# A change to a kernel

A Trainium2 kernel in raw Bass. Each change is traced through the code before it is run; then its result is given, and at the end why.

## The kernel

This version passes the check below. Parts that the changes do not touch are left out, as marked.

~~~python
from contextlib import ExitStack
import concourse.bass as bass
from concourse import mybir
F32 = mybir.dt.float32
BF16 = mybir.dt.bfloat16
F16 = mybir.dt.float16
I32 = mybir.dt.int32
ALU = mybir.AluOpType
ACT = mybir.ActivationFunctionType
AX = mybir.AxisListType.X
P = 128
TWO_PI = 6.283185307179586
TWO_PI_HI = 6.28125
TWO_PI_LO = TWO_PI - TWO_PI_HI
ROUND = 1.5 * 2.0 ** 23
PI_BELOW = 3.1415925
W_SCALE = 64.0
LN_EPS = 1e-5
SUM_TOL = 1e-5
TOP = 48
PIECES = 12
NEWTON_MAX = 28
LOWEST = -3.0e38
class Ring:
    def __init__(self, per_pass):
        self.n, self.per_pass, self.passes = 0, per_pass, 0
    def take(self):
        n = self.n
        self.n += 1
        return n % 2, n, n + self.passes * self.per_pass if self.per_pass else n
def build_kernel(nc, x, ctx_in, Wq, bq, Wk, bk, Wv, bv, Wo, bo, theta, phi, theta_noise, phi_noise, out):
    B, L, D = x.shape
    N = ctx_in.shape[3]
    H = 16
    DH = D // H
    DC = D // P
    G = H // DC
    NC = -(-N // P)
    LAST = N - (NC - 1) * P
    HALF = N // 2
    TH = NC // 2 * L
    SCALE = float(DH) ** -0.5
    NCAND = 8 * PIECES
    cuts = [N * i // PIECES for i in range(PIECES + 1)]
    USES = H + 1 + NC // 2 + 2 + 1 + 1 + DC
    assert D == DC * P and H == DC * G and N == 2 * HALF and NC % 2 == 0 and USES % 2 == 0
    es = ExitStack()
    with es:
        def sb(name, shape, dt=F32):
            return es.enter_context(nc.sbuf_tensor(name, shape, dt))
        def sem(name):
            return es.enter_context(nc.semaphore(name))
# ... lines 53 to 60 left out
        S = sb("S", [P, H, NC * P])
# ... lines 62 to 69 left out
        bo_b = sb("bo_b", [L, D])
        xq, xr, xn, x1, x2n, att = (sb(n, [L, D]) for n in ("xq", "xr", "xn", "x1", "x2n", "att"))
        sq = sb("sq", [L, 2, D])
        cand = sb("cand", [L, G, NCAND])
        top = sb("top", [L, G, TOP])
        topz, csum, gk = (sb(n, [L, G, TOP]) for n in ("topz", "csum", "gk"))
        chain0, inv_k = sb("chain0", [L, G, TOP]), sb("inv_k", [L, G, TOP])
        g_max = sb("g_max", [L, G])
        neg_tau = sb("neg_tau", [L, H])
        row_sum = sb("row_sum", [L, H])
        flag = sb("flag", [L, 2 * G])
        bit, flag_bits = sb("bit", [1, 2 * G]), sb("flag_bits", [1, 2 * G])
        flag_code, flag_i = sb("flag_code", [1, 1]), sb("flag_i", [1, 1], I32)
        again = sb("again", [P, 32])
        againT = sb("againT", [P, 32])
        again_m = sb("again_m", [P, 1])
        again_i = sb("again_i", [P, 1], I32)
        count, inv_count, new_sum, delta = (sb(n, [L, 1]) for n in ("count", "inv_count", "new_sum", "delta"))
        eps_t = sb("eps_t", [L, 1])
        eps_c = eps_t[:, :]
        scratch = cand[:, :, :].rearrange("p g n -> p (g n)").bitcast(BF16)[:, 0:N]
        st1, mv1, sd1 = sb("st1", [L, 6]), sb("mv1", [L, 2]), sb("sd1", [L, 2])
        st2, mv2, sd2 = sb("st2", [L, 6]), sb("mv2", [L, 2]), sb("sd2", [L, 2])
        work = es.enter_context(nc.psum_tensor("work", [P, 2, 2, 512], F32))
        tps = es.enter_context(nc.psum_tensor("tps", [P, 2, 512], F32))
        mix_bank = es.enter_context(nc.psum_tensor("mix_bank", [P, 512], F32))
        flag_bank = es.enter_context(nc.psum_tensor("flag_bank", [P, 512], F32))
        mix_ps, flag_ps = mix_bank[:, 0:L], flag_bank[0:1, 0:2 * G]
# ... lines 98 to 102 left out
        dve_const, angle_step = sem("dve_const"), sem("angle_step")
# ... lines 104 to 110 left out
        s_ready, tau_ready, relu_done = sem("s_ready"), sem("tau_ready"), sem("relu_done")
        flag_ready, flag_sum, verified = sem("flag_ready"), sem("flag_sum"), sem("verified")
        pT_full, pT_ready, mix_full, mix_read = (sem(n) for n in ("pT_full", "pT_ready", "mix_full", "mix_read"))
        att_ready, x1_ready, res_ready = (sem(n) for n in ("att_ready", "x1_ready", "res_ready"))
        find, tau_step, check_step, fix = sem("find"), sem("tau_step"), sem("check_step"), sem("fix")
        scores_seen = sem("scores_seen")
        ln1_stat, ln1_sd, ln1_step, xn_ready = (sem(n) for n in ("ln1_stat", "ln1_sd", "ln1_step", "xn_ready"))
        ln2_stat, ln2_sd, ln2_step, x2n_ready = (sem(n) for n in ("ln2_stat", "ln2_sd", "ln2_step", "x2n_ready"))
        x2T_ready, sq_ready, sqsum_ready, root_ready, y_ready = (
            sem(n) for n in ("x2T_ready", "sq_ready", "sqsum_ready", "root_ready", "y_ready"))
        block = es.enter_context(nc.Block())
        def passes(eng, one_pass, ring=None):
            one_pass(0, True, False)
            if ring:
                ring.passes = 0
                start = ring.n
            with eng.Fori(1, B - 1) as b:
                if ring:
                    ring.passes = b - 1
                one_pass(b, False, False)
            if ring:
                ring.passes = 0
                assert ring.n - start == ring.per_pass
                ring.n = start + (B - 2) * ring.per_pass
            one_pass(B - 1, False, True)
        @block.sync
        def _(sp):
            def load_ctx(b):
                sp.wait_ge(ctx_lo_ready, NC // 2 * b)
                sp.dma_start(ctxT_f[:, :, :],
                             ctx_in[bass.ds(b, 1), :, :, :].rearrange("a p c n -> p (a c) n")).then_inc(in_ctx, 16)
            def load_x(buf, b, done):
                sp.dma_start(buf[:, :], x[bass.ds(b, 1), :, :].rearrange("a l d -> l (a d)")).then_inc(done, 16)
            def weight(dst, src, done):
                sp.dma_start(dst, src.rearrange("(c p) n -> p c n", p=P)).then_inc(done, 16)
            load_x(xq, 0, in_xq)
            sp.dma_start(ctxT_f[:, :, :],
                         ctx_in[0:1, :, :, :].rearrange("a p c n -> p (a c) n")).then_inc(in_ctx, 16)
            for dst, src in ((bq_c, bq), (bk_c, bk), (bv_c, bv)):
                sp.dma_start(dst[:, :], src.rearrange("(m p) -> p m", p=P),
                             allow_slow_non_contiguous=True).then_inc(in_bias, 16)
            sp.dma_start(bo_b[:, :], bo.rearrange("(a n) -> a n", a=1).broadcast_to([L, D])).then_inc(in_bias, 16)
            weight(wq[:, :, :], Wq, in_wq)
            weight(S[:, 0:DC, 0:D], Wk, in_wk)
            weight(S[:, DC:2 * DC, 0:D], Wv, in_wv)
            weight(wcos[:, :, :], theta, in_angle)
            weight(v[:, 0:DC, :], theta_noise, in_angle)
            weight(wsin[:, :, :], phi, in_angle)
            weight(wo[:, :, :], Wo, in_wo)
            sp.wait_ge(xn_ready, 1)
            load_x(xq, 1, in_xq)
            sp.wait_ge(angle_step, 1)
            weight(v[:, 0:DC, :], phi_noise, in_angle)
            def one_pass(b, first, last):
                if not last:
                    if not first:
                        sp.wait_ge(xn_ready, b + 1)
                        load_x(xq, b + 1, in_xq)
                    load_ctx(b + 1)
                if first:
                    load_x(xr, 0, in_xr)
                else:
                    sp.wait_ge(x1_ready, b)
                    load_x(xr, b, in_xr)
                if not first:
                    store(b - 1)
                    sp.wait_ge(stored, 16 * b)
                    sp.sem_inc(store_seen, 1)
            def store(b):
                sp.wait_ge(y_ready, b + 1)
                sp.dma_start(out[bass.ds(b, 1), :, :].rearrange("a l d -> l (a d)"), att[:, :]).then_inc(stored, 16)
            passes(sp, one_pass)
            store(B - 1)
            sp.wait_ge(stored, 16 * B)
# ... lines 185 to 236 left out
            def residual(b):
                pool.wait_ge(in_xr, 16 * (b + 1))
                pool.tensor_tensor(xr[:, :], xr[:, :], bo_b[:, :], ALU.add).then_inc(res_ready, 1)
                pool.wait_ge(res_ready, b + 1)
            prepare(0)
            def one_pass(b, first, last):
                if not last:
                    prepare(b + 1)
                residual(b)
            passes(pool, one_pass)
        @block.tensor
        def _(pe):
            ring = Ring(USES)
            def take():
                return work[:, ring.take()[0], :, :]
            def transpose_x(src, psum):
                for c in range(DC):
                    last = nc.tensor.transpose(psum[:, c * L:(c + 1) * L], src[:, c * P:(c + 1) * P], ident[0:L, 0:L])
                return last
# ... lines 256 to 260 left out
            def project(psum, lhs, w):
                for c in range(DC):
                    last = nc.tensor.matmul(psum, lhs(c), w(c), start=(c == 0), stop=(c == DC - 1))
                return last
            def q_of(b, half, sem_before, value):
                pe.wait_ge(xT_ready, b + 1)
                pe.wait_ge(sem_before, value)
                buf = take()
                for m in (2 * half, 2 * half + 1):
                    last = project(buf[:, 0, m * L:(m + 1) * L],
                                   lambda c: wq[:, c, m * P:(m + 1) * P], lambda c: xT[:, c, :])
                last.then_inc(work_full, 1)
            def k_of(b, m, sem_before, value):
                if m == 0:
                    pe.wait_ge(ctx_lo_ready, NC // 2 * (b + 1))
                pe.wait_ge(sem_before, value)
                buf = take()
                for half in range(2):
                    last = project2(buf[:, half, 0:HALF], lambda c, i: wk2[:, i, c, m * P:(m + 1) * P],
                                    lambda c, j: ctxT2[:, j, c, half * HALF:(half + 1) * HALF])
                last.then_inc(work_full, 1)
            def v_of(b, i, last_pass):
                if i == 0:
                    pe.wait_ge(s_ready, H * (b + 1))
                elif i == 1 and last_pass:
                    pe.wait_ge(att_ready, b)
                elif i == 1:
                    pe.wait_ge(xT_ready, b + 2)
                else:
                    pe.wait_ge(v_ready, NC // 2 * b + i - 1)
                buf = take()
                for j in range(2):
                    kc = 2 * i + j
                    last = project2(buf[:, j, :], lambda c, i: ctxT2[:, i, c, kc * P:(kc + 1) * P],
                                    lambda c, j: wv2[:, j, c, :])
                last.then_inc(work_full, 1)
            def scores(b, h):
                if h % G == 0:
                    pe.wait_ge(k_lo_ready, DC * b + h // G + 1)
                if h < 2:
                    pe.wait_ge(k_f_ready, DC * (b + 1) - 1 + h)
                else:
                    pe.wait_ge(s_ready, H * b + h - 1)
                buf = take()
                for half in range(2):
                    for n, (i, j) in enumerate(((0, 0), (0, 1), (1, 0))):
                        last = nc.tensor.matmul(buf[0:L, half, 0:HALF], qz2[:, i, h // G, h % G, :],
                                                kT2[:, j, h // G, half * HALF:(half + 1) * HALF],
                                                start=(n == 0), stop=(n == 2))
                last.then_inc(work_full, 1)
            def transpose_p(b, g, j):
                if j == 0:
                    pe.wait_ge(verified, 2 * b + g // 2 + 1)
                h = G * g + j
                for half in range(2):
                    if j > 0:
                        pe.wait_ge(pT_ready, 2 * (H * b + h) + half - 1)
                    for c in range(NC // 2):
                        kc = half * NC // 2 + c
                        last = nc.tensor.transpose(tps[:, half, c * L:(c + 1) * L],
                                                   S[0:L, h, kc * P:(kc + 1) * P], ident[0:L, 0:L])
                    last.then_inc(pT_full, 1)
            def mix(b, g):
                pe.wait_ge(pT_ready, 2 * (H * b + G * (g + 1)))
                if g == 0:
                    pe.wait_ge(v_ready, NC // 2 * (b + 1))
                else:
                    pe.wait_ge(mix_read, DC * b + g)
                for kc in range(NC):
                    for j in range(G):
                        h = G * g + j
                        last = nc.tensor.matmul(mix_ps[DH * j:DH * (j + 1), :], v[:, kc, DH * h:DH * (h + 1)],
                                                pT[:, j, kc * L:(kc + 1) * L],
                                                start=(kc == 0), stop=(kc == NC - 1))
                last.then_inc(mix_full, 1)
            def sum_flags(b, part):
                pe.wait_ge(flag_ready, 2 * b + part + 1)
                nc.tensor.matmul(flag_ps, ones[0:L, :], flag[:, :], start=True, stop=True).then_inc(flag_sum, 1)
            def o_part(b, c, buf):
                pe.wait_ge(mix_read, DC * b + c + 1)
                return nc.tensor.matmul(buf[0:L, 0, :], aT[:, c, :], wo[:, c, :], start=(c == 0), stop=(c == DC - 1))
            def o_of(b, buf):
                return [o_part(b, c, buf) for c in range(DC)][-1]
            def xT_of(b, buf):
                pe.wait_ge(xn_ready, b + 1)
                return transpose_x(xn, buf[:, 1, :])
            def x2T_of(b, sem_before, value):
                pe.wait_ge(sem_before, value)
                pe.wait_ge(x2n_ready, b + 1)
                transpose_x(x2n, take()[:, 0, :]).then_inc(work_full, 1)
# ... lines 351 to 367 left out
            def one_pass(b, first, last):
                pe.wait_ge(qz_ready, 2 * G * (b + 1))
                for g in range(DC):
                    for j in range(G):
                        if not first:
                            transpose_p(b - 1, g, j)
                        scores(b, G * g + j)
                        if g == 0 and j == 0 and not first:
                            sum_flags(b - 1, 1)
                    if not first:
                        mix(b - 1, g)
                pe.wait_ge(s_ready, H * (b + 1) - 1)
                buf = take()
                if first:
                    pe.wait_ge(in_wo, 16)
                else:
                    end = o_of(b - 1, buf)
                if not last:
                    end = xT_of(b + 1, buf)
                end.then_inc(work_full, 1)
                for i in range(NC // 2):
                    v_of(b, i, last)
                if not last:
                    q_of(b + 1, 0, v_ready, NC // 2 * b + 2)
                    q_of(b + 1, 1, v_ready, NC // 2 * b + 3)
                if first:
                    k_of(b + 1, 0, q_raw_ready, 2 * (b + 1) + 1)
                    k_of(b + 1, 1, q_raw_ready, 2 * (b + 1) + 2)
                    k_of(b + 1, 2, k_f_ready, DC * (b + 1) + 1)
                    k_of(b + 1, 3, k_f_ready, DC * (b + 1) + 2)
                    sum_flags(b, 0)
                else:
                    if last:
                        x2T_of(b - 1, v_ready, NC // 2 * b + 2)
                    else:
                        x2T_of(b - 1, q_raw_ready, 2 * (b + 1) + 1)
                        k_of(b + 1, 0, q_raw_ready, 2 * (b + 1) + 2)
                    pe.wait_ge(ffn_w, 2)
                    ffn_of(b - 1, v_ready, NC // 2 * (b + 1))
                    sum_flags(b, 0)
                    if not last:
                        k_of(b + 1, 1, k_f_ready, DC * (b + 1) + 1)
                        k_of(b + 1, 2, sq_ready, b)
                        k_of(b + 1, 3, k_f_ready, DC * (b + 1) + 2)
# ... lines 412 to 427 left out
        def _(act):
            ring = Ring(USES)
            def empty():
                slot, n, count_now = ring.take()
                act.wait_ge(work_full, count_now + 1)
                return work[:, slot, :, :]
            def at_start(b):
                return isinstance(b, int) and b == 0
            def copy(dst, src, **kw):
                return nc.scalar.activation(dst, src, ACT.Copy, **kw)
            def q_of(b, half):
                ms = slice(2 * half, 2 * half + 2)
                copy(q_raw[:, ms, :], empty()[:, 0, 2 * half * L:2 * (half + 1) * L].rearrange("p (m l) -> p m l", m=2),
                     scale=SCALE).then_inc(q_raw_ready, 1)
            def ctxT_of(b, i):
                if i == 0:
                    act.wait_ge(in_ctx, 16 * (b + 1))
                at = slice(2 * i * P, min(2 * (i + 1) * P, N))
                copy(ctxT2[:, 0, :, at], ctxT_f[:, :, at]).then_inc(ctx_hi_ready, 1)
            def k_of(b, m):
                src = empty()
                for part, dst in enumerate((kT2[:, 0, m, :], k_f[:, m % 2, :])):
                    if part == 1 and (m > 1 or not at_start(b)):
                        act.wait_ge(k_lo_ready, DC * b + m - 1)
                    last = nc.scalar.activation(dst.rearrange("p (a n) -> p a n", a=2), src[:, :, 0:HALF],
                                                ACT.Identity, bias=bk_c[:, m:m + 1], scale=1.0 / W_SCALE)
                last.then_inc(k_f_ready, 1)
            def v_of(b, i):
                copy(v[:, 2 * i:2 * i + 2, :], empty()[:, :, :], scale=1.0 / W_SCALE).then_inc(v_ready, 1)
            def s_of(b, h):
                copy(S[0:L, h, 0:N].rearrange("p (a n) -> p a n", a=2),
                     empty()[0:L, :, 0:HALF]).then_inc(s_ready, 1)
            def relu(b, h):
                if h % G == 0:
                    act.wait_ge(tau_ready, DC * b + h // G + 1)
                nc.scalar.activation(S[0:L, h, 0:N], S[0:L, h, 0:N], ACT.Relu, bias=neg_tau[:, h:h + 1],
                                     accum_out=row_sum[:, h:h + 1]).then_inc(relu_done, 1)
            def pT_of(b, g, j):
                if g > 0:
                    act.wait_ge(mix_full, DC * b + g)
                for half in range(2):
                    act.wait_ge(pT_full, 2 * (H * b + G * g + j) + half + 1)
                    copy(pT[:, j, half * TH:(half + 1) * TH], tps[:, half, 0:TH]).then_inc(pT_ready, 1)
            def mix_of(b, g):
                act.wait_ge(mix_full, DC * b + g + 1)
                nc.scalar.activation(aT[:, g, :], mix_ps, ACT.Identity, bias=bv_c[:, g:g + 1]).then_inc(mix_read, 1)
            def ln_sd(b, mv, sd, stat, done):
                act.wait_ge(stat, b + 1)
                nc.scalar.activation(sd[:, 0:1], mv[:, 1:2], ACT.Sqrt, bias=eps_c).then_inc(done, 1)
            def squares(b):
                nc.scalar.activation(sq[:, :, :], empty()[0:L, :, :], ACT.Square).then_inc(sq_ready, 1)
            def root(b):
                act.wait_ge(sqsum_ready, b + 1)
                nc.scalar.activation(sq[:, 0, :], sq[:, 1, :], ACT.Sqrt).then_inc(root_ready, 1)
            def x2T_of(b):
                copy(x2T[:, :, :], empty()[:, 0, 0:DC * L].rearrange("p (m l) -> p m l", m=DC))\
                    .then_inc(x2T_ready, 1)
            def sines(i, buf):
                act.wait_ge(angle_ready, i + 1)
                nc.scalar.activation(buf[:, :, :], buf[:, :, :], ACT.Sin).then_inc(ffn_w, 1)
# ... lines 488 to 495 left out
            ln_sd(1, mv1, sd1, ln1_stat, ln1_sd)
            act.wait_ge(in_bias, 64)
            for m in range(DC):
                k_of(0, m)
            def one_pass(b, first, last):
                if first:
                    act.wait_ge(split_ready, 2)
                for g in range(DC):
                    for j in range(G):
                        if not first:
                            pT_of(b - 1, g, j)
                        s_of(b, G * g + j)
                        if g == 0 and j == 0 and not first and not last:
                            ln_sd(b + 1, mv1, sd1, ln1_stat, ln1_sd)
                        if g == DC - 1 and not first:
                            relu(b, j)
                    if not first:
                        mix_of(b - 1, g)
                src = empty()
                if not first:
                    if last:
                        act.wait_ge(stored, 16 * (b - 1))
                    copy(att[:, :], src[0:L, 0, :]).then_inc(att_ready, 1)
                if not last:
                    copy(xT[:, :, :], src[:, 1, 0:DC * L].rearrange("p (m l) -> p m l", m=DC)).then_inc(xT_ready, 1)
                if first:
                    act.wait_ge(angle_step, 9)
                for i in range(NC // 2):
                    if not first:
                        relu(b, G + i)
                    v_of(b, i)
                    if not last:
                        ctxT_of(b + 1, i)
                    if first:
                        relu(b, i)
                    if i == 1 and first:
                        sines(0, wcos)
                        sines(1, wsin)
                if first:
                    relu(b, G - 1)
                    q_of(b + 1, 0)
                    q_of(b + 1, 1)
                    for m in range(DC):
                        k_of(b + 1, m)
                        relu(b, G + m)
                    for h in range(2 * G, H):
                        relu(b, h)
                else:
                    ln_sd(b - 1, mv2, sd2, ln2_stat, ln2_sd)
                    relu(b, 2 * G - 1)
                    if not last:
                        q_of(b + 1, 0)
                        q_of(b + 1, 1)
                    relu(b, 2 * G)
                    x2T_of(b - 1)
                    relu(b, 2 * G + 1)
                    if not last:
                        k_of(b + 1, 0)
                    relu(b, 2 * G + 2)
                    relu(b, 2 * G + 3)
                    squares(b - 1)
                    root(b - 1)
                    for m in range(1, DC):
                        relu(b, 3 * G + m - 1)
                        if m == DC - 1:
                            relu(b, 3 * G + m)
                        if not last:
                            k_of(b + 1, m)
            passes(act, one_pass, ring)
            b = B - 1
            for g in range(DC):
                for j in range(G):
                    pT_of(b, g, j)
                mix_of(b, g)
            act.wait_ge(stored, 16 * (B - 1))
            copy(att[:, :], empty()[0:L, 0, :]).then_inc(att_ready, 1)
            ln_sd(b, mv2, sd2, ln2_stat, ln2_sd)
            x2T_of(b)
            squares(b)
            root(b)
        @block.vector
        def _(dve):
            FIND = G + G * (2 * TOP // 8 - 1)
            def layer_norm(b, src, in_wait, stats, mv, sd, dst, stat, sd_done, step, done):
                dve.sem_clear(step)
                in_wait()
                nc.vector.bn_stats(stats[:, :], src[:, :]).then_inc(step, 1)
                dve.wait_ge(step, 1)
                nc.vector.bn_aggr(mv[:, :], stats[:, :]).then_inc(stat, 1)
                dve.wait_ge(sd_done, b + 1)
                nc.vector.reciprocal(sd[:, 1:2], sd[:, 0:1]).then_inc(step, 1)
                dve.wait_ge(step, 2)
                nc.vector.tensor_scalar(dst[:, :], src[:, :], mv[:, 0:1], sd[:, 1:2],
                                        ALU.subtract, ALU.mult).then_inc(done, 1)
            def ln1(b):
                layer_norm(b, xq, lambda: dve.wait_ge(in_xq, 16 * (b + 1)), st1, mv1, sd1, xn,
                           ln1_stat, ln1_sd, ln1_step, xn_ready)
            def thresholds(b, g):
                base = step = 0
                dve.wait_ge(s_ready, H * b + G * (g + 1))
                dve.sem_inc(scores_seen, 1)
                dve.sem_clear(find)
                dve.sem_clear(tau_step)
                for j in range(G):
                    h = G * g + j
                    for i in range(PIECES):
                        last = nc.vector.max(cand[:, j, 8 * i:8 * i + 8], S[0:L, h, cuts[i]:cuts[i + 1]])
                    last.then_inc(find, 1)
                n = G
                for r in range(TOP // 8):
                    for j in range(G):
                        dve.wait_ge(find, base + n - G + j + 1)
                        nc.vector.max(top[:, j, 8 * r:8 * r + 8], cand[:, j, :]).then_inc(find, 1)
                    n += G
                    if r < TOP // 8 - 1:
                        for j in range(G):
                            dve.wait_ge(find, base + n - G + j + 1)
                            nc.vector.match_replace(cand[:, j, :], top[:, j, 8 * r:8 * r + 8], cand[:, j, :],
                                                    LOWEST).then_inc(find, 1)
                        n += G
                assert n == FIND
                dve.wait_ge(find, base + FIND)
                nc.vector.tensor_tensor(topz[:, :, :], top[:, :, :], top[:, :, 0:1].broadcast_to([L, G, TOP]),
                                        ALU.subtract).then_inc(tau_step, 1)
                dve.wait_ge(tau_step, step + 1)
                flat = lambda t: t[:, :, :].rearrange("p g k -> p (g k)")
                nc.vector.tensor_tensor_scan(flat(csum), flat(chain0), flat(topz), 0.0,
                                             ALU.mult, ALU.add).then_inc(tau_step, 1)
                dve.wait_ge(tau_step, step + 2)
                nc.vector.scalar_tensor_tensor(flat(gk), flat(csum), -1.0, flat(inv_k),
                                               ALU.add, ALU.mult).then_inc(tau_step, 1)
                dve.wait_ge(tau_step, step + 3)
                nc.vector.reduce_max(g_max[:, :], gk[:, :, :], AX).then_inc(tau_step, 1)
                dve.wait_ge(tau_step, step + 4)
                nc.vector.scalar_tensor_tensor(neg_tau[:, G * g:G * (g + 1)], g_max[:, :], -1.0, top[:, :, 0],
                                               ALU.mult, ALU.subtract).then_inc(tau_ready, 1)
            def newton(h, n, total):
                p = S[0:L, h, 0:N]
                nc.vector.tensor_scalar(scratch[:, :], p, 0.0, None, ALU.is_gt, ALU.add,
                                        accum_out=count[:, :]).then_inc(fix, 1)
                dve.wait_ge(fix, n + 1)
                nc.vector.reciprocal(inv_count[:, :], count[:, :]).then_inc(fix, 1)
                dve.wait_ge(fix, n + 2)
                nc.vector.scalar_tensor_tensor(delta[:, :], total, -1.0, inv_count[:, :],
                                               ALU.add, ALU.mult).then_inc(fix, 1)
                dve.wait_ge(fix, n + 3)
                nc.vector.tensor_scalar(delta[:, :], delta[:, :], 0.0, None, ALU.max).then_inc(fix, 1)
                dve.wait_ge(fix, n + 4)
                nc.vector.scalar_tensor_tensor(p, p, delta[:, :], chain0[:, 0, 0:1].broadcast_to([L, N]),
                                               ALU.subtract, ALU.max, accum_out=new_sum[:, :]).then_inc(fix, 1)
                dve.wait_ge(fix, n + 5)
                return n + 5
            def refine(h):
                dve.sem_clear(fix)
                n = newton(h, 0, row_sum[:, h:h + 1])
                n = newton(h, n, new_sum[:, :])
                nc.vector.tensor_scalar(again[0:L, 0:1], new_sum[:, :], 1.0 + SUM_TOL, None, ALU.is_gt).then_inc(fix, 1)
                dve.wait_ge(fix, n + 1)
                nc.vector.transpose(againT[:, :], again[:, :]).then_inc(fix, 1)
                dve.wait_ge(fix, n + 2)
                nc.vector.reduce_max(again_m[:, :], againT[:, :], AX).then_inc(fix, 1)
                dve.wait_ge(fix, n + 3)
                nc.vector.tensor_copy(again_i[:, :], again_m[:, :]).then_inc(fix, 1)
                dve.wait_ge(fix, n + 4)
                left = [dve.value_load(again_i[32 * q:32 * q + 1, 0:1], min_val=0, max_val=1) for q in range(P // 32)]
                with dve.If(left[0] + left[1] + left[2] + left[3] > 0):
                    with dve.Fori(0, NEWTON_MAX) as _:
                        dve.sem_clear(fix)
                        newton(h, 0, new_sum[:, :])
            def mark(b, part):
                dve.wait_ge(relu_done, H * b + 2 * G * (part + 1))
                nc.vector.tensor_scalar(flag[:, :], row_sum[:, 2 * G * part:2 * G * (part + 1)], 1.0 + SUM_TOL, None,
                                        ALU.is_gt).then_inc(flag_ready, 1)
            def settle(b, part):
                dve.sem_clear(check_step)
                dve.wait_ge(flag_sum, 2 * b + part + 1)
                nc.vector.tensor_scalar(flag_bits[:, :], flag_ps, 0.5, None, ALU.is_gt).then_inc(check_step, 1)
                dve.wait_ge(check_step, 1)
                nc.vector.scalar_tensor_tensor(flag_bits[:, :], flag_bits[:, :], 1.0, bit[:, :], ALU.mult, ALU.mult,
                                               accum_out=flag_code[:, :]).then_inc(check_step, 1)
                dve.wait_ge(check_step, 2)
                nc.vector.tensor_copy(flag_i[:, :], flag_code[:, :]).then_inc(check_step, 1)
                dve.wait_ge(check_step, 3)
                todo = dve.value_load(flag_i[0:1, 0:1], min_val=0, max_val=2 ** (2 * G) - 1)
                with dve.If(todo > 0):
                    for n in range(2 * G):
                        with dve.If((todo >> n) & 1 > 0):
                            refine(2 * G * part + n)
                dve.sem_inc(verified, 1)
            def tail1(b):
                def x1_of():
                    dve.wait_ge(att_ready, b + 1)
                    dve.wait_ge(res_ready, b + 1)
                    nc.vector.tensor_tensor(x1[:, :], att[:, :], xr[:, :], ALU.add).then_inc(x1_ready, 1)
                    dve.wait_ge(x1_ready, b + 1)
                layer_norm(b, x1, x1_of, st2, mv2, sd2, x2n, ln2_stat, ln2_sd, ln2_step, x2n_ready)
            def sum_squares(b):
                dve.wait_ge(sq_ready, b + 1)
                nc.vector.tensor_tensor(sq[:, 1, :], sq[:, 0, :], sq[:, 1, :], ALU.add).then_inc(sqsum_ready, 1)
            def tail2(b):
                dve.wait_ge(root_ready, b + 1)
                nc.vector.tensor_tensor(att[:, :], x1[:, :], sq[:, 0, :], ALU.add).then_inc(y_ready, 1)
            def angles(i, w, shift):
                n = [4 * i]
                turns = pT[:, :, :].rearrange("p g n -> p (g n)")[:, 0:DC * D].rearrange("p (c n) -> p c n", c=DC)
                def link(ins):
                    ins.then_inc(angle_step, 1)
                    n[0] += 1
                    dve.wait_ge(angle_step, n[0])
                n[0] = 8 * i
                link(nc.vector.tensor_tensor(w[:, :, :], w[:, :, :], v[:, 0:DC, :], ALU.add))
                link(nc.vector.tensor_scalar(turns, w[:, :, :], shift, 1.0 / TWO_PI, ALU.add, ALU.mult))
                link(nc.vector.tensor_scalar(turns, turns, ROUND, None, ALU.add))
                link(nc.vector.tensor_scalar(turns, turns, ROUND, None, ALU.subtract))
                link(nc.vector.scalar_tensor_tensor(w[:, :, :], turns, -TWO_PI_HI, w[:, :, :], ALU.mult, ALU.add))
                link(nc.vector.scalar_tensor_tensor(w[:, :, :], turns, -TWO_PI_LO, w[:, :, :], ALU.mult, ALU.add))
                link(nc.vector.tensor_scalar(w[:, :, :], w[:, :, :], shift, PI_BELOW, ALU.add, ALU.min))
                link(nc.vector.tensor_scalar(w[:, :, :], w[:, :, :], -PI_BELOW, None, ALU.max))
                dve.sem_inc(angle_ready, 1)
            nc.vector.memset(chain0[:, :, 1:TOP], 1.0)
            nc.vector.memset(chain0[:, :, 0:1], 0.0)
            nc.vector.memset(again[:, :], 0.0)
            for n in range(2 * G):
                nc.vector.memset(bit[:, n:n + 1], float(2 ** n))
            for k in range(TOP):
                last = nc.vector.memset(inv_k[:, :, k:k + 1], 1.0 / (k + 1))
            last.then_inc(dve_const, 1)
            nc.vector.memset(eps_c, LN_EPS).then_inc(dve_const, 2)
            dve.wait_ge(dve_const, 3)
            ln1(0)
            for n, (w2, heads, loaded) in enumerate(((wk2, slice(0, DC), in_wk), (wv2, slice(DC, 2 * DC), in_wv))):
                dve.wait_ge(loaded, 16)
                nc.vector.tensor_scalar(w2[:, 0, :, :], S[:, heads, 0:D], W_SCALE, None,
                                        ALU.mult).then_inc(weight_step, 1)
                dve.wait_ge(weight_step, n + 1)
                nc.vector.scalar_tensor_tensor(w2[:, 1, :, :], S[:, heads, 0:D], W_SCALE, w2[:, 0, :, :],
                                               ALU.mult, ALU.subtract).then_inc(split_ready, 1)
            ln1(1)
            dve.wait_ge(in_angle, 48)
            angles(0, wcos, TWO_PI / 4)
            dve.wait_ge(in_angle, 64)
            angles(1, wsin, 0.0)
            def one_pass(b, first, last):
                if not first:
                    mark(b - 1, 1)
                if not first and not last:
                    ln1(b + 1)
                if not first:
                    settle(b - 1, 1)
                thresholds(b, 0)
                thresholds(b, 1)
                thresholds(b, 2)
                if not first:
                    tail1(b - 1)
                mark(b, 0)
                thresholds(b, 3)
                if not first:
                    sum_squares(b - 1)
                settle(b, 0)
                if not first:
                    tail2(b - 1)
# ... lines 757 to 762 left out
_INS = ["x", "ctx_1024", "L0_xattn_Wq", "L0_xattn_bq", "L0_xattn_Wk", "L0_xattn_bk", "L0_xattn_Wv", "L0_xattn_bv",
        "L0_xattn_Wo", "L0_xattn_bo", "L0_ffn_theta", "L0_ffn_phi", "L0_ffn_theta_noise", "L0_ffn_phi_noise"]
def kernel(**inputs):
# ... lines 766 to 770 left out
    for name in _INS:
# ... lines 772 to 776 left out
        args.append(nc.dram_tensor(f"in_{name}", a.shape, mybir.dt.from_np(a.dtype), kind="ExternalInput").ap())
    args.append(nc.dram_tensor("out_y", inputs["x"].shape, F32, kind="ExternalOutput").ap())
# ... lines 779 to 782 left out
~~~

## The check

Each version is built for the chip and then run in the instruction-level simulator with its race detector on. The run must end, and the outputs must be finite and agree with the reference within bounds. A version can fail by a data race, a semaphore race, a deadlock, NaN or inf, wrong values, a read of memory that it has not written, or a refusal by the build. The simulator fills memory that was never written with NaN and refuses most reads of bytes that still belong to an earlier tile.

## Change 1, to the kernel above

~~~diff
--- before.py
+++ after.py
@@ -17,10 +17,9 @@
 W_SCALE = 64.0
 LN_EPS = 1e-5
 SUM_TOL = 1e-5
-TOP = 48
 PIECES = 12
+RANKS = (3, 5, 8, 8)
 NEWTON_MAX = 28
-LOWEST = -3.0e38
 class Ring:
     def __init__(self, per_pass):
         self.n, self.per_pass, self.passes = 0, per_pass, 0
@@ -70,16 +69,14 @@
         bo_b = sb("bo_b", [L, D])
         xq, xr, xn, x1, x2n, att = (sb(n, [L, D]) for n in ("xq", "xr", "xn", "x1", "x2n", "att"))
         sq = sb("sq", [L, 2, D])
-        cand = sb("cand", [L, G, NCAND])
-        top = sb("top", [L, G, TOP])
-        topz, csum, gk = (sb(n, [L, G, TOP]) for n in ("topz", "csum", "gk"))
-        chain0, inv_k = sb("chain0", [L, G, TOP]), sb("inv_k", [L, G, TOP])
-        g_max = sb("g_max", [L, G])
+        cand = sb("cand", [L, 2 * G, NCAND])
+        dif, over = sb("dif", [L, 2 * G, NCAND]), sb("over", [L, 2 * G, NCAND], BF16)
+        tau_t, f_sum, count_g = (sb(n, [L, 2 * G]) for n in ("tau_t", "f_sum", "count_g"))
+        zero = sb("zero", [L, 1])
         neg_tau = sb("neg_tau", [L, H])
         row_sum = sb("row_sum", [L, H])
         flag = sb("flag", [L, 2 * G])
-        bit, flag_bits = sb("bit", [1, 2 * G]), sb("flag_bits", [1, 2 * G])
-        flag_code, flag_i = sb("flag_code", [1, 1]), sb("flag_i", [1, 1], I32)
+        flag_i, any_i = sb("flag_i", [1, 2 * G], I32), sb("any_i", [1, 1], I32)
         again = sb("again", [P, 32])
         againT = sb("againT", [P, 32])
         again_m = sb("again_m", [P, 1])
@@ -87,7 +84,7 @@
         count, inv_count, new_sum, delta = (sb(n, [L, 1]) for n in ("count", "inv_count", "new_sum", "delta"))
         eps_t = sb("eps_t", [L, 1])
         eps_c = eps_t[:, :]
-        scratch = cand[:, :, :].rearrange("p g n -> p (g n)").bitcast(BF16)[:, 0:N]
+        scratch = dif[:, :, :].rearrange("p g n -> p (g n)").bitcast(BF16)[:, 0:N]
         st1, mv1, sd1 = sb("st1", [L, 6]), sb("mv1", [L, 2]), sb("sd1", [L, 2])
         st2, mv2, sd2 = sb("st2", [L, 6]), sb("mv2", [L, 2]), sb("sd2", [L, 2])
         work = es.enter_context(nc.psum_tensor("work", [P, 2, 2, 512], F32))
@@ -112,7 +109,7 @@
         flag_ready, flag_sum, verified = sem("flag_ready"), sem("flag_sum"), sem("verified")
         pT_full, pT_ready, mix_full, mix_read = (sem(n) for n in ("pT_full", "pT_ready", "mix_full", "mix_read"))
         att_ready, x1_ready, res_ready = (sem(n) for n in ("att_ready", "x1_ready", "res_ready"))
-        find, tau_step, check_step, fix = sem("find"), sem("tau_step"), sem("check_step"), sem("fix")
+        found, tau_step, check_step, fix = sem("found"), sem("tau_step"), sem("check_step"), sem("fix")
         scores_seen = sem("scores_seen")
         ln1_stat, ln1_sd, ln1_step, xn_ready = (sem(n) for n in ("ln1_stat", "ln1_sd", "ln1_step", "xn_ready"))
         ln2_stat, ln2_sd, ln2_step, x2n_ready = (sem(n) for n in ("ln2_stat", "ln2_sd", "ln2_step", "x2n_ready"))
@@ -458,8 +455,8 @@
                 copy(S[0:L, h, 0:N].rearrange("p (a n) -> p a n", a=2),
                      empty()[0:L, :, 0:HALF]).then_inc(s_ready, 1)
             def relu(b, h):
-                if h % G == 0:
-                    act.wait_ge(tau_ready, DC * b + h // G + 1)
+                if h % (2 * G) == 0:
+                    act.wait_ge(tau_ready, 2 * b + h // (2 * G) + 1)
                 nc.scalar.activation(S[0:L, h, 0:N], S[0:L, h, 0:N], ACT.Relu, bias=neg_tau[:, h:h + 1],
                                      accum_out=row_sum[:, h:h + 1]).then_inc(relu_done, 1)
             def pT_of(b, g, j):
@@ -507,8 +504,6 @@
                         s_of(b, G * g + j)
                         if g == 0 and j == 0 and not first and not last:
                             ln_sd(b + 1, mv1, sd1, ln1_stat, ln1_sd)
-                        if g == DC - 1 and not first:
-                            relu(b, j)
                     if not first:
                         mix_of(b - 1, g)
                 src = empty()
@@ -521,46 +516,36 @@
                 if first:
                     act.wait_ge(angle_step, 9)
                 for i in range(NC // 2):
-                    if not first:
-                        relu(b, G + i)
                     v_of(b, i)
                     if not last:
                         ctxT_of(b + 1, i)
-                    if first:
-                        relu(b, i)
+                    for h in range(3 * i, min(3 * i + 3, 2 * G)):
+                        relu(b, h)
                     if i == 1 and first:
                         sines(0, wcos)
                         sines(1, wsin)
                 if first:
-                    relu(b, G - 1)
                     q_of(b + 1, 0)
                     q_of(b + 1, 1)
                     for m in range(DC):
                         k_of(b + 1, m)
-                        relu(b, G + m)
                     for h in range(2 * G, H):
                         relu(b, h)
                 else:
                     ln_sd(b - 1, mv2, sd2, ln2_stat, ln2_sd)
-                    relu(b, 2 * G - 1)
                     if not last:
                         q_of(b + 1, 0)
                         q_of(b + 1, 1)
-                    relu(b, 2 * G)
                     x2T_of(b - 1)
-                    relu(b, 2 * G + 1)
                     if not last:
                         k_of(b + 1, 0)
-                    relu(b, 2 * G + 2)
-                    relu(b, 2 * G + 3)
                     squares(b - 1)
                     root(b - 1)
                     for m in range(1, DC):
-                        relu(b, 3 * G + m - 1)
-                        if m == DC - 1:
-                            relu(b, 3 * G + m)
                         if not last:
                             k_of(b + 1, m)
+                        for h in range(2 * G + 3 * (m - 1), min(2 * G + 3 * m, H)):
+                            relu(b, h)
             passes(act, one_pass, ring)
             b = B - 1
             for g in range(DC):
@@ -575,7 +560,6 @@
             root(b)
         @block.vector
         def _(dve):
-            FIND = G + G * (2 * TOP // 8 - 1)
             def layer_norm(b, src, in_wait, stats, mv, sd, dst, stat, sd_done, step, done):
                 dve.sem_clear(step)
                 in_wait()
@@ -590,47 +574,62 @@
             def ln1(b):
                 layer_norm(b, xq, lambda: dve.wait_ge(in_xq, 16 * (b + 1)), st1, mv1, sd1, xn,
                            ln1_stat, ln1_sd, ln1_step, xn_ready)
-            def thresholds(b, g):
-                base = step = 0
+            def maxes(b, g):
                 dve.wait_ge(s_ready, H * b + G * (g + 1))
                 dve.sem_inc(scores_seen, 1)
-                dve.sem_clear(find)
+                for j in range(G):
+                    for i in range(PIECES):
+                        last = nc.vector.max(cand[:, G * (g % 2) + j, 8 * i:8 * i + 8],
+                                             S[0:L, G * g + j, cuts[i]:cuts[i + 1]])
+                return last
+            def thresholds(b, part):
+                dve.sem_clear(found)
                 dve.sem_clear(tau_step)
-                for j in range(G):
-                    h = G * g + j
-                    for i in range(PIECES):
-                        last = nc.vector.max(cand[:, j, 8 * i:8 * i + 8], S[0:L, h, cuts[i]:cuts[i + 1]])
-                    last.then_inc(find, 1)
-                n = G
-                for r in range(TOP // 8):
-                    for j in range(G):
-                        dve.wait_ge(find, base + n - G + j + 1)
-                        nc.vector.max(top[:, j, 8 * r:8 * r + 8], cand[:, j, :]).then_inc(find, 1)
-                    n += G
-                    if r < TOP // 8 - 1:
-                        for j in range(G):
-                            dve.wait_ge(find, base + n - G + j + 1)
-                            nc.vector.match_replace(cand[:, j, :], top[:, j, 8 * r:8 * r + 8], cand[:, j, :],
-                                                    LOWEST).then_inc(find, 1)
-                        n += G
-                assert n == FIND
-                dve.wait_ge(find, base + FIND)
-                nc.vector.tensor_tensor(topz[:, :, :], top[:, :, :], top[:, :, 0:1].broadcast_to([L, G, TOP]),
-                                        ALU.subtract).then_inc(tau_step, 1)
-                dve.wait_ge(tau_step, step + 1)
-                flat = lambda t: t[:, :, :].rearrange("p g k -> p (g k)")
-                nc.vector.tensor_tensor_scan(flat(csum), flat(chain0), flat(topz), 0.0,
-                                             ALU.mult, ALU.add).then_inc(tau_step, 1)
-                dve.wait_ge(tau_step, step + 2)
-                nc.vector.scalar_tensor_tensor(flat(gk), flat(csum), -1.0, flat(inv_k),
-                                               ALU.add, ALU.mult).then_inc(tau_step, 1)
-                dve.wait_ge(tau_step, step + 3)
-                nc.vector.reduce_max(g_max[:, :], gk[:, :, :], AX).then_inc(tau_step, 1)
-                dve.wait_ge(tau_step, step + 4)
-                nc.vector.scalar_tensor_tensor(neg_tau[:, G * g:G * (g + 1)], g_max[:, :], -1.0, top[:, :, 0],
-                                               ALU.mult, ALU.subtract).then_inc(tau_ready, 1)
-            def newton(h, n, total):
-                p = S[0:L, h, 0:N]
+                maxes(b, 2 * part)
+                if part == 0:
+                    yield
+                maxes(b, 2 * part + 1).then_inc(found, 1)
+                yield
+                pieces = cand[:, :, :].rearrange("p g (i r) -> p g i r", r=8)
+                dve.wait_ge(found, 1)
+                nc.vector.tensor_reduce(f_sum[:, :], pieces[:, :, :, 0:2], mybir.AxisListType.XY,
+                                        ALU.add).then_inc(tau_step, 1)
+                dve.wait_ge(tau_step, 1)
+                nc.vector.tensor_scalar(tau_t[:, :], f_sum[:, :], -1.0, 1.0 / (2 * PIECES), ALU.add,
+                                        ALU.mult).then_inc(tau_step, 1)
+                n = 2
+                for ranks in RANKS:
+                    E = PIECES * ranks
+                    t4 = tau_t[:, :].rearrange("p (g a c) -> p g a c", a=1, c=1)
+                    dve.wait_ge(tau_step, n)
+                    nc.vector.tensor_tensor(dif[:, :, 0:E].rearrange("p g (i r) -> p g i r", r=ranks),
+                                            pieces[:, :, :, 0:ranks], t4.broadcast_to([L, 2 * G, PIECES, ranks]),
+                                            ALU.subtract).then_inc(tau_step, 1)
+                    dve.wait_ge(tau_step, n + 1)
+                    nc.vector.tensor_scalar(over[:, :, 0:E], dif[:, :, 0:E], 0.0, None, ALU.is_ge)\
+                        .then_inc(tau_step, 1)
+                    nc.vector.tensor_scalar(dif[:, :, 0:E], dif[:, :, 0:E], 0.0, None, ALU.max).then_inc(tau_step, 1)
+                    dve.wait_ge(tau_step, n + 2)
+                    nc.vector.tensor_tensor(over[:, :, 0:E // 2], over[:, :, 0:E // 2], over[:, :, E // 2:E],
+                                            ALU.add).then_inc(tau_step, 1)
+                    dve.wait_ge(tau_step, n + 4)
+                    nc.vector.reduce_sum(count_g[:, :], over[:, :, 0:E // 2], AX).then_inc(tau_step, 1)
+                    dve.wait_ge(tau_step, n + 3)
+                    nc.vector.reduce_sum(f_sum[:, :], dif[:, :, 0:E], AX).then_inc(tau_step, 1)
+                    dve.wait_ge(tau_step, n + 5)
+                    nc.vector.tensor_scalar(count_g[:, :], count_g[:, :], 1.0, None, ALU.max).then_inc(tau_step, 1)
+                    dve.wait_ge(tau_step, n + 7)
+                    nc.vector.reciprocal(count_g[:, :], count_g[:, :]).then_inc(tau_step, 1)
+                    dve.wait_ge(tau_step, n + 8)
+                    nc.vector.scalar_tensor_tensor(f_sum[:, :], f_sum[:, :], -1.0, count_g[:, :], ALU.add,
+                                                   ALU.mult).then_inc(tau_step, 1)
+                    dve.wait_ge(tau_step, n + 9)
+                    nc.vector.tensor_tensor(tau_t[:, :], tau_t[:, :], f_sum[:, :], ALU.add).then_inc(tau_step, 1)
+                    n += 10
+                dve.wait_ge(tau_step, n)
+                nc.vector.tensor_scalar(neg_tau[:, 2 * G * part:2 * G * (part + 1)], tau_t[:, :], -1.0, None,
+                                        ALU.mult).then_inc(tau_ready, 1)
+            def newton(p, n, total):
                 nc.vector.tensor_scalar(scratch[:, :], p, 0.0, None, ALU.is_gt, ALU.add,
                                         accum_out=count[:, :]).then_inc(fix, 1)
                 dve.wait_ge(fix, n + 1)
@@ -641,14 +640,15 @@
                 dve.wait_ge(fix, n + 3)
                 nc.vector.tensor_scalar(delta[:, :], delta[:, :], 0.0, None, ALU.max).then_inc(fix, 1)
                 dve.wait_ge(fix, n + 4)
-                nc.vector.scalar_tensor_tensor(p, p, delta[:, :], chain0[:, 0, 0:1].broadcast_to([L, N]),
+                nc.vector.scalar_tensor_tensor(p, p, delta[:, :], zero[:, :].broadcast_to([L, N]),
                                                ALU.subtract, ALU.max, accum_out=new_sum[:, :]).then_inc(fix, 1)
                 dve.wait_ge(fix, n + 5)
                 return n + 5
             def refine(h):
+                p = S[0:L, bass.ds(h, 1), 0:N].rearrange("p a n -> p (a n)")
                 dve.sem_clear(fix)
-                n = newton(h, 0, row_sum[:, h:h + 1])
-                n = newton(h, n, new_sum[:, :])
+                n = newton(p, 0, row_sum[:, bass.ds(h, 1)])
+                n = newton(p, n, new_sum[:, :])
                 nc.vector.tensor_scalar(again[0:L, 0:1], new_sum[:, :], 1.0 + SUM_TOL, None, ALU.is_gt).then_inc(fix, 1)
                 dve.wait_ge(fix, n + 1)
                 nc.vector.transpose(againT[:, :], again[:, :]).then_inc(fix, 1)
@@ -661,7 +661,7 @@
                 with dve.If(left[0] + left[1] + left[2] + left[3] > 0):
                     with dve.Fori(0, NEWTON_MAX) as _:
                         dve.sem_clear(fix)
-                        newton(h, 0, new_sum[:, :])
+                        newton(p, 0, new_sum[:, :])
             def mark(b, part):
                 dve.wait_ge(relu_done, H * b + 2 * G * (part + 1))
                 nc.vector.tensor_scalar(flag[:, :], row_sum[:, 2 * G * part:2 * G * (part + 1)], 1.0 + SUM_TOL, None,
@@ -669,18 +669,15 @@
             def settle(b, part):
                 dve.sem_clear(check_step)
                 dve.wait_ge(flag_sum, 2 * b + part + 1)
-                nc.vector.tensor_scalar(flag_bits[:, :], flag_ps, 0.5, None, ALU.is_gt).then_inc(check_step, 1)
-                dve.wait_ge(check_step, 1)
-                nc.vector.scalar_tensor_tensor(flag_bits[:, :], flag_bits[:, :], 1.0, bit[:, :], ALU.mult, ALU.mult,
-                                               accum_out=flag_code[:, :]).then_inc(check_step, 1)
+                nc.vector.tensor_copy(flag_i[:, :], flag_ps).then_inc(check_step, 1)
+                nc.vector.reduce_max(any_i[:, :], flag_ps, AX).then_inc(check_step, 1)
                 dve.wait_ge(check_step, 2)
-                nc.vector.tensor_copy(flag_i[:, :], flag_code[:, :]).then_inc(check_step, 1)
-                dve.wait_ge(check_step, 3)
-                todo = dve.value_load(flag_i[0:1, 0:1], min_val=0, max_val=2 ** (2 * G) - 1)
+                todo = dve.value_load(any_i[0:1, 0:1], min_val=0, max_val=L)
                 with dve.If(todo > 0):
-                    for n in range(2 * G):
-                        with dve.If((todo >> n) & 1 > 0):
-                            refine(2 * G * part + n)
+                    with dve.Fori(0, 2 * G) as n:
+                        rows = dve.value_load(flag_i[0:1, bass.ds(n, 1)], min_val=0, max_val=L)
+                        with dve.If(rows > 0):
+                            refine(n + 2 * G * part)
                 dve.sem_inc(verified, 1)
             def tail1(b):
                 def x1_of():
@@ -712,14 +709,8 @@
                 link(nc.vector.tensor_scalar(w[:, :, :], w[:, :, :], shift, PI_BELOW, ALU.add, ALU.min))
                 link(nc.vector.tensor_scalar(w[:, :, :], w[:, :, :], -PI_BELOW, None, ALU.max))
                 dve.sem_inc(angle_ready, 1)
-            nc.vector.memset(chain0[:, :, 1:TOP], 1.0)
-            nc.vector.memset(chain0[:, :, 0:1], 0.0)
             nc.vector.memset(again[:, :], 0.0)
-            for n in range(2 * G):
-                nc.vector.memset(bit[:, n:n + 1], float(2 ** n))
-            for k in range(TOP):
-                last = nc.vector.memset(inv_k[:, :, k:k + 1], 1.0 / (k + 1))
-            last.then_inc(dve_const, 1)
+            nc.vector.memset(zero[:, :], 0.0).then_inc(dve_const, 1)
             nc.vector.memset(eps_c, LN_EPS).then_inc(dve_const, 2)
             dve.wait_ge(dve_const, 3)
             ln1(0)
@@ -736,19 +727,24 @@
             dve.wait_ge(in_angle, 64)
             angles(1, wsin, 0.0)
             def one_pass(b, first, last):
+                steps = thresholds(b, 0)
+                next(steps)
                 if not first:
                     mark(b - 1, 1)
                 if not first and not last:
                     ln1(b + 1)
                 if not first:
                     settle(b - 1, 1)
-                thresholds(b, 0)
-                thresholds(b, 1)
-                thresholds(b, 2)
+                next(steps)
+                for _ in steps:
+                    pass
+                steps = thresholds(b, 1)
+                next(steps)
                 if not first:
                     tail1(b - 1)
                 mark(b, 0)
-                thresholds(b, 3)
+                for _ in steps:
+                    pass
                 if not first:
                     sum_squares(b - 1)
                 settle(b, 0)
~~~

### Trace

1. Hunks in order.
 - Constants: `TOP` and `LOWEST` go; `RANKS = (3, 5, 8, 8)` comes.
 - Buffers: `cand` grows to [L, 2G, NCAND]. `dif`, `over` (BF16), `tau_t`, `f_sum`, `count_g`, `zero` and `any_i` are new, and `flag_i` widens. `top`, `topz`, `csum`, `gk`, `chain0`, `inv_k`, `g_max`, `bit`, `flag_bits` and `flag_code` go. `scratch` moves onto `dif`.
 - Semaphores: `find` becomes `found`.
 - Scalar engine: `relu` waits on `tau_ready` once per 8 heads; relu calls move out of the score loop and are regrouped.
 - Vector engine: `thresholds` becomes a generator over half of the heads, with `maxes`. `newton` and `refine` take a runtime head. `settle` loops at run time. The memsets shrink. `one_pass` starts with `next(steps)`.
 - No hunk touches the tensor, sync or gpsimd blocks.

2. Shapes. H=16, DC=4 (the bias list and `G = H // DC` with the printed k_of(…,3)), so G=4. `USES` = 16+1+NC/2+2+1+1+4 must be even, so NC/2 is odd. Old `scratch` held 4*96*2 = 768 bf16 values and was cut to N, so NC ≤ 6; NC=2 cannot hold `v[:, 0:DC, :]`, so NC=6. New `scratch` has 8*96*2 = 1536 elements, which is enough.

3. SBUF growth. Added: 3072 (`cand`) + 3072 (`dif`) + 1536 (`over`) + about 130 bytes. Removed: 1536 + 6*768 = 6144 and small tiles. Growth is about 1.6 KiB per partition, and the total cannot be formed from the printed lines.

4. Does the relu regrouping drop a head? In the v loop, i=0,1,2 gives 0-2, 3-5, 6-7. In later passes m=1,2,3 gives 8-10, 11-13, 14-15. First pass: `range(2 * G, H)`. All 16 heads run once, and `tau_ready` is waited at h=0 for 2b+1 and at h=8 for 2b+2, matching one increment per part.

5. Do the `tau_step` counts close? Start n=2. The subtract waits 2 and makes 3; `is_ge` makes 4; the in-place max makes 5; the half add waits 4 and makes 6; `count_g` waits 6 and makes 7; `f_sum` waits 5 and makes 8; the count max waits 7 and makes 9; the reciprocal waits 9 and makes 10; the product waits 10 and makes 11; the `tau_t` add waits 11 and makes 12. So n+10 each trip, and after four trips n=42. The final op waits 42. Each producer precedes its wait on the Vector queue, which the Trainium skill's PSUM page calls strict FIFO. The next clear comes after that wait of 42, so it has no increment outstanding.

6. Operands. The subtract uses three free dimensions (8, 12, ranks) on each operand; the Trainium skill's scalar-operand page names `s3s3d3_tt` as three 3-D patterns. E is 36, 60 or 96, all even. `over` holds only 0, 1, 2, exact in BF16, and its reduction goes to F32. `any_i` and `flag_i` read `flag_ps` from PSUM, one PSUM input each. `zero` is written by its memset before `dve.wait_ge(dve_const, 3)`, and increments 1+2 still make 3.

7. Values. The start is (sum of 24 candidates − 1)/24, a lower bound of the true threshold, and each Newton step from a subset stays a lower bound. A row whose sum is above tolerance is sent to `refine`. No wrong value follows from this.

8. Does `settle(b-1, 1)`, now between the two `maxes`, destroy live candidates? `newton` writes `scratch`, which is in `dif`, and `dif` is not live until the second `next`. `cand` survives.

9. Pass 0 across engines. The vector engine runs `maxes(0, 0)` at `s_ready` 4 and `maxes(0, 1)` at 8, with no mark between because `not first` is false. The tensor engine calls no `sum_flags` in the score loop, also because of `not first`. Scores 0-15 run, the thresholds follow, `mark(0, 0)` raises `flag_ready` to 1, and `sum_flags(0, 0)` waits for 1. `mark(0, 0)` waits `relu_done` 8, which the scalar engine gives in its v loop after `tau_ready` 1; part 1 does not depend on it. Pass 0 gets through by these counts.

10. Pass 1 on the vector engine. `steps = thresholds(b, 0)` then `next(steps)` executes up to the first `yield`. Before that stands `maxes(b, 2 * part)`, whose first line is `dve.wait_ge(s_ready, H * b + G * (g + 1))`: 16+4 = 20. Only after this come `mark(b - 1, 1)` and `ln1(b + 1)`. In the old order, `mark`, `ln1` and `settle` stood ahead of the first wait on the scores of pass b.

11. Who raises `s_ready` from 16 to 20? The scalar engine's `s_of(1, 0..3)`, each behind `empty()`, which needs the tensor engine's scores(1, 0..3). The tensor loop in pass 1 reads, at g=0, j=0: `transpose_p(0, 0, 0)`, `scores(1, 0)`, then `sum_flags(b - 1, 1)`. That last call waits `pe.wait_ge(flag_ready, 2 * b + part + 1)` with b=0, part=1: value 2.

12. Can `flag_ready` reach 2? Its only printed increment is in `mark`. `mark(0, 0)` gave 1 in pass 0; the second is `mark(0, 1)`, which the vector engine issues after `maxes(1, 0)`. So the vector engine waits for `s_ready` 20, while scores(1, 1) to scores(1, 3) sit behind the tensor engine's wait for `flag_ready` 2. `s_ready` stops at 17. Neither side can move.

13. Is there a second cycle? The scalar engine, after `s_of(1, 0)`, calls `ln_sd(b + 1, mv1, sd1, ln1_stat, ln1_sd)` when B > 2 makes pass 1 not last. It waits `ln1_stat` ≥ 3. `ln1(0)` and `ln1(1)` gave 2; `ln1(2)` is after `maxes(1, 0)` on the vector engine. So `s_of(1, 1)` is also stuck behind it. This closes a loop between scalar and vector engines, independent of the first.

14. Could an omitted line release either? The waits and the increments of `flag_ready`, `s_ready` and `ln1_stat` in the loop are printed, the queues run in program order, and the diff leaves the tensor block as it was. Lines 351-367 and 412-427 are left out, but neither lies between `scores(1, 0)` and `scores(1, 1)`.

15. Weighing. Arithmetic, counts and buffer reuse hold where checked; operand acceptance by the builder and the SBUF total are the remaining doubts. The certain fault on every schedule is the new `maxes(b, 0)` wait placed ahead of `mark(b - 1, 1)` and `ln1(b + 1)`. The forecast is a hang in the second pass, with the tensor engine at `flag_ready` 2, the scalar engine at `ln1_stat` 3 and the vector engine at `s_ready` 20.

Verdict before the run: it deadlocks (chance of passing: 3 in 100).

### Result

The version deadlocked.

~~~text
DeadlockException: Deadlock detected!
simulate(): machine quiescent with 11 timeline(s) still parked — deadlock:
  Core 0: ACT waits for DVE, DVE waits for ACT.
  The program has branches, so an instruction said to be still to come may never run.
  Core 0: ACT is stuck at I-2399 (Activation, kernel.py:473): ln1_stat (Sem149) is 2 and must be >= 3. DVE I-3678 (BNStatsAggregate, kernel.py:568) would add 1, but comes 54 instructions after I-3613, where DVE is stuck.
  Core 0: DVE is stuck at I-3613 (EventSemaphore, just before kernel.py:582): s_ready (Sem131) is 17 and must be >= 20. ACT I-2395 (Activation, kernel.py:434) adds 1 on each pass of its loop, and ACT is stuck in that loop at I-2399; 31 more instructions would add to it.
  Core 0: PL is stuck at I-236 (TensorTensor, kernel.py:220): ctx_hi_ready (Sem122) is 6 and must be >= 7. ACT I-2682 (Activation, kernel.py:434) would add 1, but comes 105 instructions after I-2399, where ACT is stuck; 2 more instructions would add to it.
  Core 0: SP is stuck at I-5190 (FusedRegOps, just before kernel.py:140): x1_ready (Sem142) is 0 and must be >= 1. DVE I-4078 (TensorTensor, kernel.py:686) would add 1, but comes 315 instructions after I-3613, where DVE is stuck; 2 more instructions would add to it.
  Core 0: P
~~~

## Trying a fix

Steps 10 to 13 found it: DVE is parked at `s_ready` 17 of 20, ACT at `ln1_stat` 2 of 3. The printed message is cut before any PE line. With the Tensor and Scalar streams left as they are, the first `maxes` must follow `mark` and `ln1`, yet stay ahead of `settle`, preserving the intended overlap.

~~~diff
--- before.py
+++ after.py
@@ -728,10 +728,10 @@
             angles(1, wsin, 0.0)
             def one_pass(b, first, last):
-                steps = thresholds(b, 0)
-                next(steps)
                 if not first:
                     mark(b - 1, 1)
                 if not first and not last:
                     ln1(b + 1)
+                steps = thresholds(b, 0)
+                next(steps)
                 if not first:
                     settle(b - 1, 1)
~~~

`mark(b - 1, 1)` needs only the previous pass's relus, and `ln1(b + 1)` only `s_of(b, 0)`. Scores 1 to 3 then proceed; their transposes need `verified` 2b-1, already given, so `maxes(b, 0)` ends before `settle(b - 1, 1)`. Counts, buffers and SBUF total are unchanged. The remaining risk is a later fault that the hang hid: the runtime-indexed `refine`, values, or a left-out wait on `scores_seen`. A pass is likely. Chance of passing: 82 in 100.

The patched version passed the check.

The run confirms that the move cures the hang, in the simulator (the patched version was not run on a chip). It gives up `maxes(b, 0)` ahead of `mark` and `ln1`, keeping it ahead of `settle`. The forecast's "`ln1(b + 1)` only `s_of(b, 0)`" is false: it also waits for `in_xq` and `ln_sd`. A wait on `scores_seen` would stand in left-out lines.

## Why change 1 failed

The rule, from the code: each engine runs its stream in order, so a wait cannot be met by an increment that stands behind another wait of the same cycle. Before the change, `mark`, `ln1` and `settle` preceded the pass's first score wait. A chip would hang too: the Trainium skill's page on debugging hangs lists unsatisfiable semaphore waits as a usual cause (not run).

The trace in hindsight. Steps 10 to 13 decided it, and they hold. Step 13 is the reported pair; the Tensor engine's cycle of steps 11 and 12 follows from the code.

In step 9, "part 1 does not depend on it" holds for the data but not for the queue: `mark(b, 0)` stands before the second `for _ in steps`, so the rest of `thresholds(0, 1)` comes after the wait for `relu_done` 8. The first eight relus wait for `tau_ready` 1, and neither they nor what stands before them on the Scalar queue needs the thresholds of part 1, so pass 0 still gets through.

The patched version has neither cycle. The version of change 1 was built and ran into its second pass, which already settles the doubts left open in step 15 on operand acceptance by the builder and the SBUF total.

Step 2 inferred NC=6 from partly unseen shapes; the message's `ctx_hi_ready` 6 fits three increments per load, if, as is likely, a left-out line makes those of the first load.

To carry over. When a wait is moved ahead of other work in an engine's stream, check on every other engine whether the increments that meet it stand, directly or through further waits, behind waits for that delayed work.
